# Ordering the last shared-expert gate products on GpSimd before the expert-token gathers that reuse their SBUF

A Trainium2 kernel in raw Bass, reviewed for correctness before it was run.

## The reference

~~~python
import numpy as np
import jax
import jax.numpy as jnp
def _softmax(x, axis=-1):
    return jax.nn.softmax(x, axis=axis)
def _gelu(x):
    return jax.nn.gelu(x, approximate=True)
def _silu(x):
    return jax.nn.silu(x)
def _sigmoid(x):
    return jax.nn.sigmoid(x)
def _layernorm(x, axis=-1, eps=1e-05):
    m = jnp.mean(x, axis=axis, keepdims=True)
    v = jnp.var(x, axis=axis, keepdims=True)
    return (x - m) / jnp.sqrt(v + eps)
def _scatter_add(tgt, idx, src, axis=0):
    return tgt.at[idx].add(src)
def _segment_sum(src, seg, n):
    return jax.ops.segment_sum(src, seg, n)
kernel_name = 'mk_sandwich_d1_jaxref_r8_52352d'
def setup_inputs(seed: int=0):
    np.random.seed(seed)
    _w = jnp.asarray
    def _L0_attn_setup():
        import jax, jax.numpy as jnp
        import numpy as np
        import math
        B, T, E = (2, 256, 256)
        G, QPG, D = (4, 4, 128)
        def sinusoidal_pe(t, d, dtype):
            pos = jnp.arange(t, dtype=jnp.float32)[:, None]
            i = jnp.arange(0, d, 2, dtype=jnp.float32)
            inv_freq = jnp.exp(-(jnp.log(10000.0) * i / d))
            ang = pos * inv_freq
            pe = jnp.zeros((t, d), dtype=jnp.float32)
            pe = pe.at[:, 0::2].set(jnp.sin(ang)).at[:, 1::2].set(jnp.cos(ang))
            return pe.astype(dtype)
        key = jax.random.key(seed)
        ks = jax.random.split(key, 6)
        s = lambda fan_in: 1.0 / math.sqrt(fan_in)
        return {'x': jax.random.normal(ks[0], (B, T, E), dtype=jnp.float32), 'wq': jax.random.uniform(ks[1], (E, G * QPG * D), jnp.float32, -s(E), s(E)), 'bq': jax.random.uniform(ks[2], (G * QPG * D,), jnp.float32, -s(E), s(E)), 'wkv': jax.random.uniform(ks[3], (E, 2 * G * D), jnp.float32, -s(E), s(E)), 'bkv': jax.random.uniform(ks[4], (2 * G * D,), jnp.float32, -s(E), s(E)), 'wo': jax.random.uniform(ks[5], (G * QPG * D, E), jnp.float32, -s(G * QPG * D), s(G * QPG * D))}
    _L0_attn_in = _L0_attn_setup()
    def _L0_ffn_setup():
        import jax, jax.numpy as jnp
        import numpy as np
        H = 256
        F = 176
        E = 64
        TOP_K = 6
        CAP = 64
        SCALE = 1.0
        F_SH = 2 * F
        B, S = (1, 256)
        key = jax.random.key(seed)
        ks = jax.random.split(key, 8)
        s = 0.02
        return {'hidden_states': jax.random.normal(ks[0], (B, S, H), jnp.float32), 'gate_w': jax.random.normal(ks[1], (E, H), jnp.float32) * s, 'w_gate': jax.random.normal(ks[2], (E, H, F), jnp.float32) * s, 'w_up': jax.random.normal(ks[3], (E, H, F), jnp.float32) * s, 'w_down': jax.random.normal(ks[4], (E, F, H), jnp.float32) * s, 'sh_gate': jax.random.normal(ks[5], (F_SH, H), jnp.float32) * s, 'sh_up': jax.random.normal(ks[6], (F_SH, H), jnp.float32) * s, 'sh_down': jax.random.normal(ks[7], (H, F_SH), jnp.float32) * s}
    _L0_ffn_in = _L0_ffn_setup()
    _d = {'L0_attn_x': _L0_attn_in['x'], 'L0_attn_wq': _L0_attn_in['wq'], 'L0_attn_bq': _L0_attn_in['bq'], 'L0_attn_wkv': _L0_attn_in['wkv'], 'L0_attn_bkv': _L0_attn_in['bkv'], 'L0_attn_wo': _L0_attn_in['wo'], 'L0_ffn_gate_w': _L0_ffn_in['gate_w'], 'L0_ffn_w_gate': _L0_ffn_in['w_gate'], 'L0_ffn_w_up': _L0_ffn_in['w_up'], 'L0_ffn_w_down': _L0_ffn_in['w_down'], 'L0_ffn_sh_gate': _L0_ffn_in['sh_gate'], 'L0_ffn_sh_up': _L0_ffn_in['sh_up'], 'L0_ffn_sh_down': _L0_ffn_in['sh_down']}
    _x0 = _d['L0_attn_x']
    _d['L0_attn_x'] = jax.random.normal(jax.random.fold_in(jax.random.key(seed), 1), (8, 512, 256), dtype=_x0.dtype)
    del _x0
    return _d
def reference(L0_attn_x, L0_attn_wq, L0_attn_bq, L0_attn_wkv, L0_attn_bkv, L0_attn_wo, L0_ffn_gate_w, L0_ffn_w_gate, L0_ffn_w_up, L0_ffn_w_down, L0_ffn_sh_gate, L0_ffn_sh_up, L0_ffn_sh_down):
    def _L0_attn_ref(x, wq, bq, wkv, bkv, wo):
        import jax, jax.numpy as jnp
        import numpy as np
        import math
        B, T, E = (2, 256, 256)
        G, QPG, D = (4, 4, 128)
        def sinusoidal_pe(t, d, dtype):
            pos = jnp.arange(t, dtype=jnp.float32)[:, None]
            i = jnp.arange(0, d, 2, dtype=jnp.float32)
            inv_freq = jnp.exp(-(jnp.log(10000.0) * i / d))
            ang = pos * inv_freq
            pe = jnp.zeros((t, d), dtype=jnp.float32)
            pe = pe.at[:, 0::2].set(jnp.sin(ang)).at[:, 1::2].set(jnp.cos(ang))
            return pe.astype(dtype)
        b, t, e = x.shape
        q = (x @ wq + bq).reshape(b, t, G, QPG, D).transpose(0, 2, 3, 1, 4)
        kv = (x @ wkv + bkv).reshape(b, t, G, 1, 2 * D).transpose(0, 2, 3, 1, 4)
        k, v = (kv[..., :D], kv[..., D:])
        pe = sinusoidal_pe(t, D, x.dtype)
        q = q + pe
        k = k + pe
        scores = jnp.einsum('bgqtd,bgksd->bgqts', q, k) / math.sqrt(D)
        causal = jnp.tril(jnp.ones((t, t), dtype=bool))
        scores = jnp.where(causal, scores, -jnp.inf)
        probs = jax.nn.softmax(scores, axis=-1)
        out = jnp.einsum('bgqts,bgksd->btgqd', probs, v).reshape(b, t, G * QPG * D)
        return out @ wo
    def _L0_ffn_ref(hidden_states, gate_w, w_gate, w_up, w_down, sh_gate, sh_up, sh_down):
        import jax, jax.numpy as jnp
        import numpy as np
        H = 256
        F = 176
        E = 64
        TOP_K = 6
        CAP = 64
        SCALE = 1.0
        F_SH = 2 * F
        B, S = (1, 256)
        b, s, _ = hidden_states.shape
        x = hidden_states.reshape(-1, H)
        T = x.shape[0]
        logits = x.astype(jnp.float32) @ gate_w.astype(jnp.float32).T
        scores = jax.nn.softmax(logits, axis=-1)
        topk_w, topk_idx = jax.lax.top_k(scores, TOP_K)
        topk_w = topk_w * SCALE
        eid = topk_idx.reshape(-1)
        x_exp = jnp.repeat(x, TOP_K, axis=0)
        order = jnp.argsort(eid)
        eid_s = eid[order]
        counts = jnp.bincount(eid, length=E)
        starts = jnp.cumsum(counts) - counts
        pos = jnp.arange(T * TOP_K) - starts[eid_s]
        valid = pos < CAP
        pos_c = jnp.where(valid, pos, CAP)
        buf = jnp.zeros((E, CAP + 1, H), x.dtype).at[eid_s, pos_c].set(x_exp[order])
        g = jax.nn.silu(jnp.einsum('ech,ehf->ecf', buf, w_gate))
        u = jnp.einsum('ech,ehf->ecf', buf, w_up)
        d = jnp.einsum('ecf,efh->ech', g * u, w_down)
        out_s = jnp.where(valid[:, None], d[eid_s, pos_c], 0.0)
        out_exp = jnp.zeros_like(out_s).at[order].set(out_s)
        y = jnp.einsum('tkh,tk->th', out_exp.reshape(T, TOP_K, H), topk_w)
        y = y.astype(x.dtype).reshape(b, s, H)
        gs = jax.nn.silu(hidden_states @ sh_gate.T)
        us = hidden_states @ sh_up.T
        y = y + gs * us @ sh_down.T
        return y
    x = L0_attn_x
    x = x + _layernorm(_L0_attn_ref(_layernorm(x, axis=-1), L0_attn_wq, L0_attn_bq, L0_attn_wkv, L0_attn_bkv, L0_attn_wo), axis=-1)
    x = x + _layernorm(_L0_ffn_ref(_layernorm(x, axis=-1), L0_ffn_gate_w, L0_ffn_w_gate, L0_ffn_w_up, L0_ffn_w_down, L0_ffn_sh_gate, L0_ffn_sh_up, L0_ffn_sh_down), axis=-1)
    return x
_drawn_inputs = setup_inputs
def setup_inputs(seed=0):
    import zlib
    import numpy as np
    out = dict(_drawn_inputs(seed))
    spreads = {}
    factors = {'L0_attn_bq': 2.822,
     'L0_ffn_gate_w': 3.506,
     'L0_ffn_w_gate': 2.861,
     'L0_ffn_w_up': 2.748,
     'L0_ffn_w_down': 2.758}
    for name, (base, spread) in spreads.items():
        noise = np.random.default_rng([zlib.crc32(name.encode()), seed]).standard_normal(out[name].shape)
        drawn = base * np.exp(spread * noise) if base else spread * noise
        out[name] = jnp.asarray(drawn.astype(out[name].dtype))
    for name, factor in factors.items():
        out[name] = (out[name] * factor).astype(out[name].dtype)
    return out
~~~

## The kernel before

This version failed with a data race:

~~~text
RaceCondition: Single-core race (core 0)
WRITE(xg1_155) without proper synchronization with prior op READ(act_p0_152) which is Pool instruction #977, but this WRITE is only synchronized with Pool instructions through #975. The current op is SDMA packets on SWDGE queue 0 (qPoolDynamic) engines 0,1,2,3,4,5,6,7,8,9,10,11,12,13,14,15 (#1 on engine 0).
Prior Instruction I-2299 :  PL TensorTensor wait:S[a_high1]>=5 out=[dt.float32r@ab_l_183_set+256:[[768, 128], [1, 256]]] in=[dt.float32@act_p0_152_set:[[256, 128], [1, 256]], dt.float32@ab_h_182_set+256:[[768, 128], [1, 256]]] op=AluOpType.subtract  update:S[a_low1]++1
Current Instruction I-2308 :  PL DMACopy out=[dt.float32@xg1_155_set:[[320, 128], [1, 320]]] in=[dt.float32@token_table_set:[[320, 4097], [1, 320]], dt.uint32@idx_g_178_set+1:[[32, 128], [1, 1]], R[Pool_last_index_2306]] queue=qPoolDynamic mode=Copy oob_is_err=True cce_op=AluOpType.bypass single_packet=False ant_dge_precooked=False  update:S[dma_g1]+=16
Prior Instruction Traceback:
  File 
~~~

Parts that the change does not touch are left out, as marked.

~~~python
from contextlib import ExitStack
import concourse.bass as bass
from concourse import mybir
F32 = mybir.dt.float32
F32R = mybir.dt.float32r
BF16 = mybir.dt.bfloat16
I32 = mybir.dt.int32
U32 = mybir.dt.uint32
ALU = mybir.AluOpType
ACT = mybir.ActivationFunctionType
AX = mybir.AxisListType.X
P = 128
TOP_K = 6
CAP = 64
EPS = 1e-5
BIG = 3.0e38
MASKED = -1.0e30
class Chan:
    def __init__(self, bank, full, taken):
        self.bank, self.full, self.taken = bank, full, taken
def build(nc, x, wq, bqT, wkv, bkvT, wo, gwT, w_in, w_out, sgT, suT, sdT, consts, out):
    NB, T, E = x.shape
    NQ = wq.shape[1] // P
    NG = wkv.shape[1] // (2 * P)
    QPG = NQ // NG
    TT = T // P
    EC = E // P
    NE, F = 2 * w_in.shape[0], w_in.shape[4] // 2
    FS = sgT.shape[1]
    NT = NB * T
    FCH = [(f, min(P, FS - f)) for f in range(0, FS, P)]
    NF = len(FCH)
    HT = T // 2
    F2 = F // 2
    ROW = E + NE
    TRASH = 2 * CAP
    SUMROWS = NT + TRASH
    S4 = float(P) ** -0.25
    N = NB * NQ
    NP = NE // 2
    LAST = NB - 1
    assert T == 512 and E == 256 and F % 2 == 0 and NE == 64 and NQ == 16 and NG == 4 and NF == 3
    table = nc.dram_tensor("token_table", [NT + 1, ROW], F32, kind="Internal").ap()
    x2_dram = nc.dram_tensor("x2_rows", [NT, E], F32, kind="Internal").ap()
    firsts_dram = nc.dram_tensor("first_tokens", [1, NE // 2 * CAP], F32, kind="Internal").ap()
    sums = nc.dram_tensor("ffn_sums", [2 * SUMROWS, E], F32, kind="Internal").ap()
# ... lines 47 to 54 left out
    with ExitStack() as ctx:
        def sem(name):
            return ctx.enter_context(nc.semaphore(name))
# ... lines 58 to 74 left out
        su_h, su_l = (place(f"su_{s}", [P, EC, FS], F32R) for s in "hl")
        sd_h, sd_l = (place(f"sd_{s}", [P, NF, E], F32R) for s in "hl")
        gw = place("gw", [P, EC, 2, NE], F32R)
        ident = place("ident", [P, P], F32)
# ... lines 79 to 108 left out
        gated = place("act", [P, HT], F32)
        a_h, a_l = (place(f"a_{s}", [P, NF, HT], F32R) for s in "hl")
        stage_end = at[0]
        at[0] = ytr_at
# ... lines 113 to 134 left out
        STG = 2048
# ... lines 136 to 138 left out
        NW, NWA = 12, 8
# ... lines 140 to 156 left out
        NX, ND = 8, 4
# ... lines 158 to 177 left out
        x2b_h, x2b_l = (place(f"x2b_{s}", [P, EC, HT], F32R) for s in "hl")
        ab_h, ab_l = (place(f"ab_{s}", [P, NF, HT], F32R) for s in "hl")
        sig_b = place("sig_b", [P, HT], F32)
        gated_b = place("act_b", [P, HT], F32)
# ... lines 182 to 194 left out
        RING = ("s0", "t0", "s1", "t1", "f")
        bank = {n: ctx.enter_context(nc.psum_tensor(f"bank_{n}", [P, 512], F32))
# ... lines 197 to 224 left out
        tanh_raw = sem("tanh_raw")
        tanh_made, gate_made, a_high, a_low = ([sem(f"{n}{k}") for k in range(2)]
                                               for n in ("tanh_made", "gate_made", "a_high", "a_low"))
        shift_made = sem("shift_made")
        tok_made, gates_out, gates_made = (sem(n) for n in ("tok_made", "gates_out", "gates_made"))
# ... lines 230 to 239 left out
        BESIDE = {
# ... lines 241 to 245 left out
        QUIET = {
            (2, 3): ("stat1",), (3, 3): ("norm1",), (4, 1): ("stat2",), (5, 1): ("norm2",), (11, 0): ("statx",),
            (13, 1): ("normx",)}
        LATER = [(name, NB - 2, (k,)) for name in ("gu", "sd") for k in range(2)]
        TOKENS = ("x2t", "rt", "mt", "gu", "sd", "stat1", "norm1", "stat2", "norm2")
        AHEAD = ("tx", "statx", "normx")
        RING_ORDER = (("b", 3, 1), ("t", 0, 2), ("s", 3, 0), ("t", 3, 1), ("b", 0, 0), ("b", 1, 0), ("s", 2, 0),
                      ("t", 2, 1), ("s", 1, 0), ("t", 1, 1), ("s", 0, 0), ("b", 2, 0))
        V_ORDER, V_LATE = (3, 2, 1, 0), (2, 3)
# ... lines 255 to 279 left out
        USE, POS = {}, {}
# ... lines 281 to 294 left out
        GATES = ((L1, 1, 1), (L1, 1, 2), (L1, 0, 1), (L1, 0, 2), (LAST, 1, 0), (LAST, 1, 1), (LAST, 1, 2),
# ... lines 296 to 306 left out
        def x2_of(b, k):
            if (b, k) == (LAST - 1, 0):
                return x2c_h, x2c_l
            return (x2b_h, x2b_l) if (b, k) == (LAST, 1) else (x2_h, x2_l)
        def lane_of(b, k):
            return 1 - k if b >= LAST - 1 else 0
        def nth(b, k):
            if b < LAST - 1:
                return 2 * b + k
# ... lines 316 to 345 left out
        DVE_FIRST = len(parts)
# ... lines 347 to 351 left out
        NWO = len(parts) - DVE_FIRST
        wq_parts(1)
        DVE_PARTS = [*range(DVE_FIRST), *range(DVE_FIRST + NWO, len(parts))]
# ... lines 355 to 365 left out
        NSPLIT = len(parts)
        LATE = 6
        POOL_PARTS = [n for n in range(NSPLIT) if n not in DVE_PARTS]
# ... lines 369 to 375 left out
        ZERO_PER = 2048 // E * P
        NZ = 16 * (-(-(2 * SUMROWS - NT) // ZERO_PER) + 1)
# ... lines 378 to 500 left out
        def tensor_program(pe):
# ... lines 502 to 652 left out
            def shared_down(b, k):
                bk, full, taken, u = use("sd", b, k)
                lane = lane_of(b, k)
                ah, al = lanes[lane][0:2]
                pe.wait_ge(taken, u)
                pe.wait_ge(a_low[lane], NF * nth(b, k) + NF)
                for i in range(2):
                    for n, (f0, fn) in enumerate(FCH):
# ... lines 661 to 677 left out
            for m in range(N + 4):
# ... lines 679 to 709 left out
                beside(m, 2)
            for n in range(NF):
                gate_up(LAST - 1, 1, n)
            gate_up(LAST - 1, 0, 0)
# ... lines 714 to 725 left out
            shared_down(LAST - 1, 0)
            for n in range(NF):
                gate_up(LAST, 0, n)
            shared_down(LAST, 1)
# ... lines 730 to 791 left out
        def scalar_program(act):
# ... lines 793 to 856 left out
            def gate_tanh_(b, k, n):
                bk, full, _, u = use("gu", b, k, n)
                fn = FCH[n][1]
                act.wait_ge(full, u + 1)
                act.activation(lanes[lane_of(b, k)][2][0:fn, :], bk[0:fn, 0:HT], ACT.Tanh, scale=0.5
                               ).then_inc(tanh_made[lane_of(b, k)], 1)
            def gate_high(b, k, n):
                _, _, taken, u = use("gu", b, k, n)
                lane, fn = lane_of(b, k), FCH[n][1]
                act.wait_ge(taken, u + 1)
                act.activation(lanes[lane][0][0:fn, n, :], lanes[lane][3][0:fn, :], ACT.Copy
# ... lines 868 to 929 left out
            def gate_out(step):
                b, k, n = GATES[step]
                bk, full, taken, u = use("gu", b, k, n)
                r, fn = step % 2, FCH[n][1]
# ... lines 934 to 940 left out
            def last_tanh():
                b, k, n = GATES[-1]
                bk, full, _, u = use("gu", b, k, n)
                act.wait_ge(full, u + 1)
                fn = FCH[n][1]
                act.activation(lanes[lane_of(b, k)][2][0:fn, :], bk[0:fn, 0:HT], ACT.Tanh, scale=0.5).then_inc(gates_out, 1)
            def gate_in_high(step):
                b, k, n = GATES[step]
                lane, fn = lane_of(b, k), FCH[n][1]
                made = act_p[step % 2] if step < len(GATES) - 1 else lanes[lane][3]
                act.wait_ge(gates_made, step + 1)
                act.activation(lanes[lane][0][0:fn, n, :], made[0:fn, :], ACT.Copy).then_inc(a_high[lane], 1)
# ... lines 953 to 1027 left out
        def vector_program(dve):
# ... lines 1029 to 1046 left out
            VARS = [("x", 0)]
# ... lines 1048 to 1197 left out
            def gate_silu(b, k, n):
                bk, _, _, _ = use("gu", b, k, n)
                lane, fn = lane_of(b, k), FCH[n][1]
                s_ = lanes[lane][2][0:fn, :]
                dve.wait_ge(tanh_made[lane], NF * nth(b, k) + n + 1)
                done(dve.scalar_tensor_tensor(out=s_, in0=s_, scalar=1.0, in1=bk[0:fn, 0:HT], op0=ALU.add,
                                              op1=ALU.mult))
            def gate_up(b, k, n):
                bk, _, taken, _ = use("gu", b, k, n)
                lane, fn = lane_of(b, k), FCH[n][1]
                count = NF * nth(b, k) + n
                gate_silu(b, k, n)
                if count:
                    dve.wait_ge(a_low[lane], count)
                dve.scalar_tensor_tensor(out=lanes[lane][3][0:fn, :], in0=lanes[lane][2][0:fn, :], scalar=0.5,
                                         in1=bk[0:fn, HT:2 * HT], op0=ALU.mult, op1=ALU.mult).then_inc(taken, 1)
# ... lines 1214 to 1345 left out
            dve.scalar_tensor_tensor(out=aside2[0:NE, :], in0=sct2[0:NE, :], scalar=copy_at[0:NE, 1:2],
                                     in1=slot, op0=ALU.subtract, op1=ALU.add).then_inc(slots_made, 1)
            b, k, n = GATES[-1]
            bk, _, _, _ = use("gu", b, k, n)
            lane, fn = lane_of(b, k), FCH[n][1]
            high, low, s_, made = (t[0:fn] for t in lanes[lane])
            dve.wait_ge(gates_out, len(GATES))
            done(dve.scalar_tensor_tensor(out=s_, in0=s_, scalar=1.0, in1=bk[0:fn, 0:HT], op0=ALU.add, op1=ALU.mult))
            dve.wait_ge(gates_made, len(GATES) - 1)
            dve.wait_ge(a_low[lane], NF * nth(b, k))
            dve.scalar_tensor_tensor(out=made, in0=s_, scalar=0.5, in1=bk[0:fn, HT:2 * HT],
                                     op0=ALU.mult, op1=ALU.mult).then_inc(gates_made, 1)
# ... lines 1358 to 1366 left out
            dve.wait_ge(index_made, 1)
            dve.wait_ge(a_high[lane], NF * nth(b, k) + n + 1)
            dve.tensor_tensor(low[:, n, :], made, plain(high[:, n, :]), ALU.subtract).then_inc(a_low[lane], 1)
            def targets(j):
                r, at_ = j % 2, slice(CAP, 2 * CAP)
                done(dve.tensor_reduce(twice[r][at_, :], same[r][at_, :], AX, ALU.max))
                dve.scalar_tensor_tensor(out=idx_s[at_, j:j + 1], in0=twice[r][at_, :], scalar=second[at_, 2, j:j + 1],
                                         in1=second[at_, 1, j:j + 1], op0=ALU.mult, op1=ALU.add
                                         ).then_inc(target_made, 1)
            def expert_act(j):
                r, bk = j % 2, bank[f"s{j % 2}"]
                gate, up = bk[:, 0:F], bk[:, F:2 * F]
                x_ = ex[r][:]
                dve.wait_ge(dma_g[j % NX], 16 * (j // NX + 1))
                for u in range(2):
                    q = slice(u * CAP, (u + 1) * CAP)
                    e = E + 2 * j + u
                    last = dve.tensor_scalar(half_w[r][q, :], xg[j % NX][q, e:e + 1], 0.5, None, ALU.mult)
                last.then_inc(half_made, 1)
                dve.wait_ge(half_made, j + 1)
                dve.wait_ge(gate_tanh, j + 1)
                dve.scalar_tensor_tensor(out=x_, in0=x_, scalar=1.0, in1=gate, op0=ALU.add, op1=ALU.mult)
                if j > 1:
                    dve.wait_ge(same_in, j - 1)
                at_ = slice(CAP, 2 * CAP)
                if not j:
                    dve.wait_ge(dma_firsts_in, 32)
                k, m = divmod(j, NP // 2)
                dve.tensor_scalar(same[r][at_, :], firsts[k][at_, m, :], second[at_, 0, j:j + 1], None,
                                  ALU.is_equal).then_inc(same_made, 1)
                dve.wait_ge(same_made, j + 1)
                if j > 1:
                    dve.wait_ge(act_turned, j - 1)
                dve.scalar_tensor_tensor(out=ag[r][:], in0=x_, scalar=half_w[r][:], in1=up, op0=ALU.mult,
                                         op1=ALU.mult).then_inc(act_made, 1)
            for j in range(NP):
                expert_act(j)
                targets(j)
            def add_sums(b):
                dve.wait_ge(dma_f[b], 32)
                dve.tensor_tensor(fa[b][:], fa[b][:], fb[b][:], ALU.add).then_inc(sum_dve, 1)
            def statistics(b):
                dve.wait_ge(sum_dve, b + 1)
                for k in range(TT):
                    last = dve.bn_stats(fstat[b % 2][:, k, :], fa[b][:, k, :])
                last.then_inc(stats_made, 1)
            def aggregates(b):
                for k in range(TT):
                    last = dve.bn_aggr(fmv[b % 2][:, k, :], fstat[b % 2][:, k, :])
                last.then_inc(var_made, 1)
            def bias(b):
                dve.wait_ge(inv_made, len(VARS) + b + 1)
                dve.scalar_tensor_tensor(out=fnw[b][:, 1, :], in0=fmv[b % 2][:, :, 0:1].rearrange("p i o -> p (i o)"),
                                         scalar=-1.0, in1=fnw[b][:, 0, :], op0=ALU.mult, op1=ALU.mult
                                         ).then_inc(bias_made, 1)
            def residual_out(b, parts=1):
                for k in range(parts):
                    dve.wait_ge(final_normed, TT * b + TT // parts * (k + 1))
                    if b == 0:
                        dve.wait_ge(dma_x2in, 16 * NB)
                    q = slice(TT // parts * k, TT // parts * (k + 1))
                    dve.tensor_tensor(fa[b][:, q, :], fa[b][:, q, :], fx[b][:, q, :], ALU.add).then_inc(final_made, 1)
            for b in range(NB):
                add_sums(b)
                statistics(b)
                if b > 1:
                    residual_out(b - 2)
                if b:
                    bias(b - 1)
                dve.wait_ge(stats_made, b + 1)
                aggregates(b)
            bias(LAST)
            residual_out(LAST - 1)
            residual_out(LAST, 2)
        def gpsimd_program(pool):
            steps, variances = [0], [0]
            def done(instruction):
                steps[0] += 1
                instruction.then_inc(pool_step, 1)
                pool.wait_ge(pool_step, steps[0])
            def position(l_, h_, step):
                p_ = POS[step]
                pool.wait_ge(pos_high, p_ + 1)
                for cols in (slice(T - P, T), slice(0, T - P)):
                    pool.tensor_tensor(l_[:, cols], q_sum[:, cols], plain(h_)[:, cols], ALU.subtract
                                       ).then_inc(pos_low, 1)
            def make_q(n):
                position(q_l[:, n % 2, :], q_h[:, n % 2, :], ("q", n))
            def make_k(b, g):
                position(k_l[:, g, :], k_h[:, g, :], ("k", b, g))
            def normalise(n, i):
                r = n % 2
                p_ = prob[:, r, tri[i]:tri[i + 1]]
                pool.wait_ge(row_inv, 4 * n + TT - i)
                pool.tensor_tensor(p_, p_, rinv[:, r, i:i + 1].to_broadcast([P, (i + 1) * P]), ALU.mult
                                   ).then_inc(prob_made, 1)
            def inverse_root(mvt, nwt, n):
                variances[0] += 1
                pool.wait_ge(var_made, variances[0])
                y = nwt[:, 0, 0:n]
                done(pool.tensor_scalar(y, mvt[:, 0:n, 1:2].rearrange("p i o -> p (i o)"), EPS, None, ALU.add))
                pool.tensor_tensor(y, y, minus_half[:, 0:n], ALU.pow).then_inc(inv_made, 1)
            def inverse_root_half(mvt, nwt, k):
                variances[0] += 1
                pool.wait_ge(var_made, variances[0])
                q = slice(2 * k, 2 * k + 2)
                y = nwt[:, 0, q]
                done(pool.tensor_scalar(y, mvt[:, q, 1:2].rearrange("p i o -> p (i o)"), EPS, None, ALU.add))
                pool.tensor_tensor(y, y, minus_half[:, 0:2], ALU.pow).then_inc(inv_made, 1)
            def add_x(b):
                pool.wait_ge(dma_x, 16 * x_again(b))
                pool.wait_ge(y_normed, b + 1)
                pool.tensor_tensor(xio[:], xio[:], rows[:, :, 0:E], ALU.add).then_inc(x2_made, 1)
            def gate_low(b, k, n):
                lane, fn = lane_of(b, k), FCH[n][1]
                pool.wait_ge(a_high[lane], NF * nth(b, k) + n + 1)
                ah, al, _, ac = lanes[lane]
                pool.tensor_tensor(al[0:fn, n, :], ac[0:fn, :], plain(ah[0:fn, n, :]), ALU.subtract
                                   ).then_inc(a_low[lane], 1)
            take = {"k": make_k, "q": make_q, "gu": gate_low}
            def quiet(step):
                if step[0][:4] == "stat":
                    inverse_root(mv, nw, TT)
                elif step[0] == "norm1":
                    add_x(step[1])
            def taken_out(n, ph):
                step = due(BESIDE, n, ph) if n >= 0 else None
                if step and step[0] in take:
                    take[step[0]](*step[1:])
            def quiet_step(n, ph):
                step = due(QUIET, n, ph) if n >= 0 else None
                if step:
                    quiet(step)
            def split(i):
                if i < len(POOL_PARTS):
                    n = POOL_PARTS[i]
                    _, src, hi, lo, _ = parts[n]
                    pool.wait_ge(split_high, n + 1)
                    pool.tensor_tensor(lo, src, plain(hi), ALU.subtract).then_inc(rest_low, 1)
            pool.memset(zero_f, 0.0).then_inc(zero_made, 1)
            done(pool.memset(minus_half[:], -0.5))
            inverse_root(mv, nw, TT)
            pool.wait_ge(consts_made, 1)
            make_k(0, 0)
            make_q(0)
            make_q(1)
            split(0)
            for m in range(N + 4):
                if has(m - 1):
                    normalise(m - 1, 1)
                taken_out(m - 1, 2)
                if has(m - 1):
                    normalise(m - 1, 0)
                if m in (1, 2):
                    split(3 * m)
                taken_out(m - 1, 3)
                if m in (1, 2):
                    split(3 * m + 1)
                quiet_step(m, 0)
                taken_out(m, 0)
                quiet_step(m, 1)
                taken_out(m, 1)
                quiet_step(m, 2)
                if has(m):
                    normalise(m, 3)
                if m == 0:
                    split(1)
                if has(m):
                    normalise(m, 2)
                if m < 2:
                    split(3 * m + 2)
                elif m > LATE:
                    split(NWO + m - LATE - 1)
                quiet_step(m, 3)
            def gate_product(step):
                _, _, n = GATES[step]
                r, fn = step % 2, FCH[n][1]
                s_, a_ = sig_p[r][0:fn, :], act_p[r][0:fn, :]
                pool.wait_ge(gates_out, step + 1)
                done(pool.tensor_tensor(s_, s_, gate_s[r][0:fn, :], ALU.mult))
                pool.tensor_tensor(a_, s_, up_s[r][0:fn, :], ALU.mult).then_inc(gates_made, 1)
            def product_low(step):
                b, k, n = GATES[step]
                lane, fn = lane_of(b, k), FCH[n][1]
                high, low = (t[0:fn, n, :] for t in lanes[lane][0:2])
                pool.wait_ge(a_high[lane], NF * nth(b, k) + n + 1)
                pool.tensor_tensor(low, act_p[step % 2][0:fn, :], plain(high), ALU.subtract).then_inc(a_low[lane], 1)
            for mvt, nwt in ((mv, nw), (mv2, nw2)):
                for k in range(2):
                    inverse_root_half(mvt, nwt, k)
            gate_product(0)
            gate_product(1)
            gate_low(L1, 1, 0)
            product_low(0)
            gate_low(L1, 0, 0)
            product_low(1)
            for step in range(2, len(GATES) - 1):
                gate_product(step)
                if step > 2:
                    product_low(step - 1)
            product_low(len(GATES) - 2)
            pool.wait_ge(index_made, 1)
            pool.wait_ge(dma_rows, 16 * NB)
            pool.wait_ge(dma_zero, NZ)
            def gather(j):
                if j >= NX:
                    pool.wait_ge(half_made, j - NX + 1)
                pool.indirect_dma_start(
                    xg[j % NX][:], None, table, bass.IndirectOffsetOnAxis(idx_g[:, j:j + 1].bitcast(U32), 0)
                ).then_inc(dma_g[j % NX], 16)
            def scatter(j):
                if j > 1:
                    pool.wait_ge(dma_s[j % 2], 16 * (j // 2))
                elif not j:
                    pool.wait_ge(dma_ffn[0], 16 * NB)
                    pool.wait_ge(dma_ffn[1], 16 * NB)
                pool.wait_ge(target_made, j + 1)
                pool.wait_ge(d_made, j + 1)
                pool.indirect_dma_start(
                    sums, bass.IndirectOffsetOnAxis(idx_s[:, j:j + 1].bitcast(U32), 0), dsum[j % ND][:], None,
                    compute_op=ALU.add).then_inc(dma_s[j % 2], 16)
            for j in range(NX - 1):
                gather(j)
            for j in range(NP):
                if j + NX - 1 < NP:
                    gather(j + NX - 1)
                scatter(j)
            for b in range(NB):
                inverse_root(fmv[b % 2], fnw[b], TT)
        block = ctx.enter_context(nc.Block())
        @block.sync
        def _(e):
            sync_program(e)
        @block.gpsimd
        def _(e):
            gpsimd_program(e)
        @block.scalar
        def _(e):
            scalar_program(e)
        @block.vector
        def _(e):
            vector_program(e)
        @block.tensor
        def _(e):
            tensor_program(e)
def shape_constants(T, d, NT, cap):
    import numpy as np
    half = T // 2
    pos = np.arange(T, dtype=np.float32)[:, None]
    i = np.arange(0, d, 2, dtype=np.float32)
    inv_freq = np.exp(-(np.log(np.float32(10000.0)) * i / np.float32(d))).astype(np.float32)
    ang = (pos * inv_freq).astype(np.float32)
    pe = np.zeros((T, d), np.float32)
    pe[:, 0::2], pe[:, 1::2] = np.sin(ang), np.cos(ang)
    ident = np.eye(d, dtype=np.float32)
    pe_t = (pe.T * np.float32(float(d) ** -0.25)).astype(np.float32)
    keys = np.broadcast_to(-np.arange(half, dtype=np.float32), (d, half))
    copy_of = (np.arange(d) // 2 % 2 * (NT + 2 * cap)).astype(np.float32)
    copy_at = np.stack([copy_of, copy_of + NT], axis=1).astype(np.float32)
    causal = np.where(np.arange(d)[None, :] > np.arange(d)[:, None], MASKED, 0.0).astype(np.float32)
    return np.ascontiguousarray(np.concatenate([ident, pe_t, keys, causal, copy_at], axis=1))
def pairs_in(w_gate, w_up):
    import numpy as np
    both = np.concatenate([w_gate, w_up], axis=2)
    n, e, f = both.shape
    return both.reshape(n // 2, 2, e // 2, 2, f).transpose(0, 2, 1, 3, 4)
def pairs_out(w_down):
    n, f, e = w_down.shape
    return w_down.reshape(n // 2, 2, f // 2, 2, e).transpose(0, 2, 1, 3, 4)
def kernel(**inputs):
    import numpy as np
    import concourse.bacc as bacc
    from concourse.bass_utils import run_bass_kernel_spmd
    a = {k: np.asarray(v) for k, v in inputs.items()}
    x = a["L0_attn_x"]
    B, T, E = x.shape
    nq = a["L0_attn_wq"].shape[1] // P
    arrays = {
        "x": x,
        "wq": a["L0_attn_wq"],
        "bqT": a["L0_attn_bq"].reshape(nq, P).T,
        "wkv": a["L0_attn_wkv"],
        "bkvT": a["L0_attn_bkv"].reshape(-1, P).T,
        "wo": a["L0_attn_wo"],
        "gwT": a["L0_ffn_gate_w"].T,
        "w_in": pairs_in(a["L0_ffn_w_gate"], a["L0_ffn_w_up"]),
        "w_out": pairs_out(a["L0_ffn_w_down"]),
        "sgT": a["L0_ffn_sh_gate"].T,
        "suT": a["L0_ffn_sh_up"].T,
        "sdT": a["L0_ffn_sh_down"].T,
        "consts": shape_constants(T, P, B * T, CAP),
    }
    arrays = {k: np.ascontiguousarray(v) for k, v in arrays.items()}
    nc = bacc.Bacc("TRN2", target_bir_lowering=False, num_devices=1)
    args = [nc.dram_tensor(f"in_{k}", v.shape, mybir.dt.from_np(v.dtype), kind="ExternalInput").ap()
            for k, v in arrays.items()]
    out = nc.dram_tensor("out_0", x.shape, F32, kind="ExternalOutput").ap()
    build(nc, *args, out)
    r = run_bass_kernel_spmd(nc, [{f"in_{k}": v for k, v in arrays.items()}], core_ids=[0])
    return r.results[0]["out_0"]
~~~

## The change

The gathers into `xg` reuse SBUF that held `act_p`, the product buffers of the shared-expert gates. Their DMA writes were not ordered after the last two GpSimd subtractions that read `act_p`. The change makes the GpSimd queue wait, before it starts gathering, until `a_low` shows that those two low-part subtractions are complete. It reuses the count that each subtraction already raises, so it needs no new semaphore and no extra engine work.

~~~diff
--- before.py
+++ after.py
@@ -1564,8 +1564,10 @@
                 gate_product(step)
                 if step > 2:
                     product_low(step - 1)
             product_low(len(GATES) - 2)
+            for b, k, n in GATES[-3:-1]:
+                pool.wait_ge(a_low[lane_of(b, k)], NF * nth(b, k) + n + 1)
             pool.wait_ge(index_made, 1)
             pool.wait_ge(dma_rows, 16 * NB)
             pool.wait_ge(dma_zero, NZ)
             def gather(j):
~~~

## The check

The check is the build for the chip, then a run in the instruction-level simulator with its race detector on. The run must end, and the outputs must be finite and agree with the reference within bounds. The ways it can end:

A. it passes
B. a data race: two accesses to the same memory (SBUF, PSUM or DRAM) that nothing orders, a PSUM bank conflict among them
C. a semaphore race: a wait that different increments can meet, or an increment or clear that is not ordered with a wait and can change what the wait sees
D. deadlock or hang: instructions wait on each other for ever, whether the build finds the cycle, the simulator stops, or the run times out
E. NaN or inf turns up in an output or on the way
F. wrong values: finite, but they differ from the reference by more than the check allows
G. a read of memory that was never written or still holds another tile's data, or an access out of bounds
H. the build refuses the kernel: no space, an operand or instruction that the hardware rules do not allow, or a check of the builder such as low-precision accumulation
I. the chip stops the program with an error

## The review, before the run

**What the old failure says.** The reported read is `product_low` with output `ab_l+256` (so `n = 1`) and input `act_p0` (an even step). The visible part of `GATES` has seven entries. With (LAST,0,0..2) as the tail, this read is step 8, (LAST,0,1), the last `product_low` on Pool. Pool #975 is then the second multiply of `gate_product(8)`, #976 is `product_low(7)` and #977 is `product_low(8)`. #975 was covered through `gates_made` → ACT `gate_in_high` → `a_high`. #976 and #977 were covered by nothing. The Trainium skill's GPSIMD Engine Reference says that issue order on Pool does not imply completion, so a completion wait is the right kind of repair.

**Which values are waited for.** `GATES[-3:-1]` is steps 7 and 8. `lane_of(LAST, 0)` is 1. On lane 1 the visits are (L1,0) and then (LAST,0), so `nth` should be 0 and 1. `nth` for these blocks is partly hidden, but every other count uses the same formula. The new waits are therefore `a_low[1] >= 4` and `a_low[1] >= 5`.

**Who increments `a_low[1]`.**
- Pool raises it to 3 with `gate_low(L1,0,0)` and the products of steps 2 and 3.
- Pool adds one each for #976 and #977.
- DVE adds one for step 9, at `dve.tensor_tensor(low[:, n, :], made, ...).then_inc(a_low[lane], 1)`.

The total is 6. The tensor engine's existing wait in `shared_down` is `NF * nth + NF = 6`. It needs every increment, so their order never mattered to it.

**Is the DVE increment ordered after #976 and #977?** Before it, DVE waits for:
- `gates_made >= len(GATES) - 1`, which proves Pool only through #975;
- `a_low[lane] >= NF * nth(b, k)`, which is 3, the previous visit;
- `index_made >= 1`, whose visible uses do not depend on the last Pool subtractions;
- `a_high[lane] >= 6`, raised by ACT, whose visible `gate_in_high` waits only on `gates_made`.

None of these covers #976 or #977. One legal order is 3, then DVE (4), then #976 (5), with #977 still reading `act_p0`. The new `>= 5` wait passes there, and it does not order gather 1 behind that read of `act_p0`. Likewise `>= 4` can be met by DVE alone. These partial counts can be reached by different sets of increments from two engines that nothing orders.

The code treats `gates_made` differently. Pool and DVE both raise it, but DVE first waits for Pool's nine, so each intermediate value has one meaning. `a_low[1]` had no such guard for Pool's last two increments and did not need one until the values 4 and 5 were waited on. Favourable simulated timing does not supply the missing edge. Lines 1358 to 1366 are hidden and could contain one, but no visible line suggests it.

**Deadlock.** Pool waits on its own earlier instructions, whose `a_high` inputs do not depend on the gathers. A total of 5 is reachable from Pool alone. Safe.

**Other users of the overlapped buffers.** ACT's reads of `act_p` precede its `a_high` increments, which Pool waits on. `gate_s`, `up_s` and `sig_p` are finished by #975. Both `act_p` slots are named by the two steps. The placement of xg2 to xg7 is hidden, and the old run stopped at gather 1, so another overlap there remains possible.

**Gather and scatter counts.** Reuse of `xg` waits on `half_made >= j - NX + 1`. Each slot's `dma_g` gains 16 per use, matching `16 * (j // NX + 1)`. The completion rule in the Trainium skill's DMA: Bandwidth & Descriptors page is met. Unchanged.

**Numerics, shapes, build.** The change adds only waits. There are no new operands, no new space and no arithmetic change.

**Least trusted place.** `pool.wait_ge(a_low[lane_of(b, k)], NF * nth(b, k) + n + 1)`, because of DVE's share in lane 1's count. A Pool-only completion count such as `pool_step`, or a DVE wait for `a_low[lane] >= NF * nth(b, k) + n` before its own increment, would remove the ambiguity.

Chances: A 24%, B 13%, C 56%, D 2%, E 1%, F 2%, G 1%, H 0.5%, I 0.5%.

Forecast: C

## The result

The version failed with a semaphore race.

~~~text
SemaphoreRace: DVE (I-11891) increments semaphore 183:a_low1 from 5 to 6 and is not ordered after Pool (I-2303)'s wait for it >= 4, which can be met by Pool (I-2297) (incremented it to 4) and also by this update: on hardware the wait may pass after either.
~~~

## The repair

A later version passed the same check. Against the failing version:

~~~diff
--- before.py
+++ after.py
@@ -1360,18 +1360,19 @@
             for u in range(2):
                 at_ = slice(u * CAP, (u + 1) * CAP)
                 dve.tensor_copy(idx_g[at_, :], turned[at_, 0, :, u])
             dve.tensor_copy(idx_s[0:CAP, :], turned[0:CAP, 1, :, 0])
             at_ = slice(CAP, 2 * CAP)
             dve.tensor_copy(second[at_, 0:2, :], turned[at_, 0:2, :, 1])
             dve.tensor_scalar(second[at_, 2, :], turned[at_, 2, :, 1], -1.0, None, ALU.mult).then_inc(index_made, 1)
             dve.wait_ge(index_made, 1)
             dve.wait_ge(a_high[lane], NF * nth(b, k) + n + 1)
+            dve.wait_ge(a_low[lane], NF * nth(b, k) + n)
             dve.tensor_tensor(low[:, n, :], made, plain(high[:, n, :]), ALU.subtract).then_inc(a_low[lane], 1)
             def targets(j):
                 r, at_ = j % 2, slice(CAP, 2 * CAP)
                 done(dve.tensor_reduce(twice[r][at_, :], same[r][at_, :], AX, ALU.max))
                 dve.scalar_tensor_tensor(out=idx_s[at_, j:j + 1], in0=twice[r][at_, :], scalar=second[at_, 2, j:j + 1],
                                          in1=second[at_, 1, j:j + 1], op0=ALU.mult, op1=ALU.add
                                          ).then_inc(target_made, 1)
             def expert_act(j):
                 r, bk = j % 2, bank[f"s{j % 2}"]
~~~

## Why

**The fault.** The added loop makes Pool wait for partial values of a count that two engines raise:

`for b, k, n in GATES[-3:-1]:`
`pool.wait_ge(a_low[lane_of(b, k)], NF * nth(b, k) + n + 1)`

The two tool messages fix the numbers. In the earlier data race, the Pool subtraction that read `act_p0` waited for `a_high1 >= 5` and wrote at offset 256, which is chunk `n = 1`. Then `NF * nth + n + 1 = 5` gives `nth = 1` on lane 1. The new waits are therefore `a_low[1] >= 4` and `>= 5`.

**Who raises `a_low[1]`.**
- Pool brings it to 3 with the three subtractions of the lane's earlier visit.
- Pool raises it once in each of the last two `product_low` calls. The message says that I-2297 "incremented it to 4". I-2299, the reader in the earlier failure, is the other.
- DVE raises it once, in `dve.tensor_tensor(low[:, n, :], made, plain(high[:, n, :]), ALU.subtract).then_inc(a_low[lane], 1)`. That is I-11891.

In the simulated run DVE came last, "from 5 to 6". Nothing forced that. Before its increment DVE waited for:
- `gates_made >= len(GATES) - 1`, which Pool's multiplies raise, not its subtractions;
- `a_low[lane] >= NF * nth(b, k)`, which is 3 and was met by the earlier visit;
- `index_made`, which the repair's context shows DVE itself raising;
- `a_high[lane] >= 6`, which ACT raises after waiting on `gates_made`.

As printed, none of these needs I-2297 or I-2299 to have finished, and the message agrees that DVE's update can meet the wait for 4. The count may go 3, DVE to 4, I-2297 to 5. Then the wait for 4 passes on DVE's increment. The wait for 5 passes while I-2299 still reads `act_p0`, and it does not order the gather into `xg1` behind that read.

The checker reports the first wait, "for it >= 4, which can be met by Pool (I-2297) (incremented it to 4) and also by this update". By the same arithmetic the wait for 5 is equally ambiguous. The tool did not report that one.

**The repair.** It is one line, before DVE's subtraction: `dve.wait_ge(a_low[lane], NF * nth(b, k) + n)`. `GATES[-1]` is the lane's chunk 2, so the value is 3 + 2 = 5. Without DVE's own increment, the lane reaches 5 only when both Pool subtractions are complete. DVE's increment can then only be the sixth, so 4 and 5 each mean Pool progress alone.

This cures the fault and does not merely silence the checker. It does not place DVE's increment after Pool's wait instruction. It places it after the increments that satisfy that wait, so a late-sampling Pool can only see a larger count that implies the same completions. The rest of the printed diff is context.

The new DVE wait adds no cycle. The two Pool subtractions wait for ACT's `a_high`, and Pool's own wait on `index_made` comes after them in Pool's order. The repaired version ran to the end and passed.

**What else follows.** The Pool waits of the failing version stay in the passing one. With the DVE wait they also remove the original race on `xg1` and `act_p0`.

Waiting on Pool for 6, the lane's full count, would also need every increment and so be unambiguous, but it would tie the gathers to DVE's last subtraction (not run).

**Not settled.** The runs do not show whether timing on a chip ever lets DVE overtake the two subtractions.

## On a chip

Harm was not shown: if DVE's increment lands before that of Pool's last subtraction, Pool's wait for 5 can pass while that subtraction still reads `act_p0`, but whether the gather can then overwrite it, so that the low part of that gate product comes out wrong with no error, is not settled here. This rests on the code's counts and on the GPSIMD Engine Reference in the Trainium skill, which says that a following Pool instruction does not wait for all cores to finish the previous one; how likely that timing is was not shown.

## The review in hindsight

The review was right in letter and cause. The deciding step was to list every engine that raises `a_low[1]` and then ask what DVE waits for before its increment: "None of these covers #976 or #977." It worked out the bad order with numbers, "3, then DVE (4), then #976 (5)". It also noted that the existing `shared_down` wait of 6 needs every increment and so never exposed the ambiguity.

It compared the count with `gates_made`, which Pool and DVE also share but where DVE first waits for Pool's share. The DVE wait it proposed, `a_low[lane] >= NF * nth(b, k) + n`, is the line that the repair adds.

Its other suggestion, a count such as `pool_step`, is less well supported. `product_low` already attaches `a_low` to the subtraction, and no instruction printed here carries two increments.

## What to carry to other kernels

When a change adds a wait on an existing semaphore, list every engine that raises it and ask whether the waited value can be reached by a different set of increments. A wait for the full total of a count shared by two engines needs every increment; for a partial value, check what orders the later engine's increment after the earlier engine's share, such as a wait for that share before it adds its own. The values seen in one simulated run do not supply that order: here DVE was in fact last, and the checker still rejected the wait.
